# A change to a kernel

A Trainium2 kernel in raw Bass. Each change is traced through the code before it is run; then its result is given, and at the end why.

## The inputs

From the reference program:

~~~python
kernel_name = 'mk_gnn_resnorm_d2_gnn_r32_086d25'
~~~

The reference program's inputs, by name, type and shape:

~~~text
x: float32 [3125, 256]
src: int32 [53125]
dst: int32 [53125]
edge_attr_32: float32 [53125, 32]
edge_type_3: int32 [53125]
L0_gnn_w1q: float32 [256, 256]
L0_gnn_b1q: float32 [256]
L0_gnn_w1k: float32 [256, 256]
L0_gnn_b1k: float32 [256]
L0_gnn_w1v: float32 [256, 256]
L0_gnn_b1v: float32 [256]
L0_gnn_w1s: float32 [256, 256]
L0_gnn_b1s: float32 [256]
L0_gnn_g1: float32 [256]
L0_gnn_be1: float32 [256]
L0_gnn_w2q: float32 [256, 256]
L0_gnn_b2q: float32 [256]
L0_gnn_w2k: float32 [256, 256]
L0_gnn_b2k: float32 [256]
L0_gnn_w2v: float32 [256, 256]
L0_gnn_b2v: float32 [256]
L0_gnn_w2s: float32 [256, 256]
L0_gnn_b2s: float32 [256]
L0_gnn_g2: float32 [256]
L0_gnn_be2: float32 [256]
L1_gnn_W: float32 [3, 3, 256, 256]
L1_gnn_root: float32 [3, 256, 256]
L1_gnn_bias: float32 [3, 256]
L1_gnn_nn_w: float32 [256, 32]
L1_gnn_nn_b: float32 [256]
~~~

## The kernel

This version passes the check below. Parts that the changes do not touch are left out, as marked.

~~~python
from contextlib import ExitStack
import concourse.bass as bass
from concourse import mybir
ALU = mybir.AluOpType
ACT = mybir.ActivationFunctionType
AX = mybir.AxisListType
F32 = mybir.dt.float32
BF16 = mybir.dt.bfloat16
I32 = mybir.dt.int32
P = 128
N, D = 3125, 256
E = 53125
# ... lines 13 to 15 left out
NREL = 3
W = 32
NW = -(-N // W)
NT = -(-N // P)
WPT = P // W
NWP = NT * WPT
NP = NT * P
NTAIL = N - (NT - 1) * P
T = (E + NW * (P - 1)) // P
U = 8
TU = 2 * U
Q = 4
QUADS = TU // Q
RL = 4
TRIPS = T // TU
PAIRS = T // 2
EP, EJ = 128, 416
# ... lines 33 to 38 left out
REC = 36
C_SRC, C_DL, C_SEG = ND, ND + 1, ND + 2
SEG = NREL * W
# ... lines 42 to 47 stand in the diff
DG = 5
HG, OG = 5, 4
# ... lines 50 to 56 stand in the diff
        self.sem, self.n = sem, 0
    def inc(self, instruction, by=1):
        instruction.then_inc(self.sem, by)
        self.n += by
        return self.n
def live(trip, u, lag):
    return not isinstance(trip, int) or 0 <= trip * U + u - lag < PAIRS
def run_steps(eng, lag, step):
    for u in range(U):
        step(0, u)
    with eng.Fori(1, TRIPS) as trip:
        for u in range(U):
# ... lines 69 to 74 stand in the diff
    return trip * (QUADS // 2) + u // 4
def wait_freed(eng, sem, value):
    if not isinstance(value, int) or value > 0:
        eng.wait_ge(sem, value)
def build(nc, a, out):
    ctx = ExitStack()
    with ctx:
        def sb(name, shape, dt):
            return ctx.enter_context(nc.sbuf_tensor(name, shape, dt))
        def sem(name):
            return ctx.enter_context(nc.semaphore(name))
        def dram(name, shape, dt=F32):
            return nc.dram_tensor(name, shape, dt, kind="Internal").ap()
        rec_d = dram("edge_records", (P * T, REC))
# ... lines 89 to 94 stand in the diff
        ones_b = sb("ones_b", [P, P], BF16)
        ones_f = sb("ones_f", [P, 1], F32)
        zeros_b = sb("zeros_b", [EP, CG * NW], BF16)
# ... lines 98 to 108 left out
        wts = sb("wts", [P, 2, 4, 2, D], F32)
# ... lines 110 to 114 left out
        bias_r = sb("bias_r", [P, 3, D], F32)
        nnw = sb("nnw", [P, 2, ND], F32)
        nnwt = sb("nnwt", [P, D], F32)
        ht_flat = sb("ht", [P, 2 * NP], F32)
        ht = ht_flat[:, :].rearrange("p (c n) -> p c n", c=2)
        REGION = 2 * NP + NWP * P + NWP * VW
        region = sb("region", [P, REGION], F32)
        at = 0
        st = region[:, 0:2 * NP].rearrange("p (c n) -> p c n", c=2)
        qblk = region[:, 2 * NP:2 * NP + NWP * P].rearrange("p (w c m) -> p w c m", c=2, m=2 * W)
        at = 2 * NP + NWP * P
        acc_flat = region[:, at:at + NWP * VW]
        acc = acc_flat.rearrange("p (w v) -> p w v", v=VW)
        chunk = region[:, at:at + 2 * UC * REC].rearrange("p (b t r) -> p b t r", b=2, r=REC)
        x1 = region[:, at:at + NT * D].rearrange("p (i f) -> p i f", f=D)
        racc = region[:, 0:2 * NREL * NP].rearrange("p (s n) -> p s n", n=NP)
        assert 2 * NREL * NP <= at and 2 * UC * REC <= NWP * VW and NT * D <= NWP * VW
        gring = sb("gring", [P, TU // 2, KVW], F32)
        gring_ht = ht_flat[:, 0:TU // 2 * KVW].rearrange("p (u k) -> p u k", k=KVW)
        gring_r = gring[:, :, :].rearrange("p u k -> p (u k)")[:, 0:TU * D].rearrange("p (u f) -> p u f", f=D)
        def kv_slot(i):
            return gring[:, i, :] if i < TU // 2 else gring_ht[:, i - TU // 2, :]
        xr = sb("xr", [P, 3, D], F32)
# ... lines 138 to 143 stand in the diff
        def sort_space(n, dt=F32):
            space = region[0:EP, sort_at[0]:sort_at[0] + n]
            sort_at[0] += n
# ... lines 147 to 154 left out
        assert sort_at[0] <= REGION
# ... lines 156 to 174 left out
        assert 2 * UC * ND <= behind
        behind += 2 * RL * (P + 1)
        dlt_out = ht_flat[:, behind:behind + T // 2].bitcast(BF16).rearrange("p (q e) -> p q e", e=P)
        behind += T // 2
        xs = ht_flat[:, behind:behind + 4 * (P + 1)].rearrange("p (s e) -> p s e", e=P + 1)
        behind += 4 * (P + 1)
        assert behind <= 2 * NP
        rings = sb("rings", [P, 2 * 4 * P + TU // 2 * 4 * W + Q * P + 2 * Q * P + 4 * P], F32)
        ring_at = [0]
        def ring_space(n):
            space = rings[:, ring_at[0]:ring_at[0] + n]
# ... lines 186 to 190 left out
        dlb = ring_space(Q * P).bitcast(BF16).rearrange("p (h m) -> p h m", h=2)
        mask = ring_space(2 * Q * P).rearrange("p (h t e) -> p h t e", h=2, t=Q)
        stage = rings[0:EP, 0:GU * CG * REC].rearrange("p (g c r) -> p g c r", g=GU, c=CG)
# ... lines 194 to 202 stand in the diff
        def ln_space(k):
            space = prod[:, :, :].rearrange("p s f -> p (s f)")[:, ln_at[0]:ln_at[0] + NT * k]
            ln_at[0] += NT * k
# ... lines 206 to 213 left out
        bank = [ctx.enter_context(nc.psum_tensor(f"bank{i}", [P, 512], F32)) for i in range(8)]
        s_edges = sem("s_edges")
        s_small = sem("s_small")
        s_wr = [sem(f"s_wr{l}") for l in range(3)]
# ... lines 218 to 240 left out
        s_g = [sem(f"s_g{i}") for i in range(U)]
# ... lines 242 to 251 left out
        s_h = sem("s_h")
        s_eat = [sem(f"s_eat{i}") for i in range(2)]
        s_oh, s_ew, s_prod, s_msg, s_sp, s_racc, s_rc = (sem(n) for n in ("s_oh", "s_ew", "s_prod", "s_msg", "s_sp", "s_racc", "s_rc"))
        s_clr = sem("s_clr")
        s_dn = sem("s_dn")
# ... lines 257 to 262 stand in the diff
        pool_n, vec_n = Count(s_pool), Count(s_vec)
        events = {}
        def event(name):
            if name not in events:
                events[name] = sem("e_" + name)
            return events[name]
        ROWSTEPS = 8
        NPROJ = [NT + 2 * 2 * NB + NT, 2 * 2 * NB + NT]
# ... lines 271 to 277 stand in the diff
            step(g.memset(ident[:, :], 0.0))
            step(g.memset(before[:, :], 1.0))
            step(g.memset(ones_b[:, :], 1.0))
# ... lines 281 to 287 left out
            step(g.memset(nnwt[:, :], 0.0))
            step(g.iota(iota_w[:, :, :], pattern=[[1, NW], [0, CG]], base=0, channel_multiplier=0,
                        allow_small_or_imprecise_dtypes=True))
            step(g.iota(iota_seg[:, :], pattern=[[1, SEG]], base=0, channel_multiplier=0,
                        allow_small_or_imprecise_dtypes=True))
            step(g.iota(iota_t, pattern=[[1, T]], base=0, channel_multiplier=0,
                        allow_small_or_imprecise_dtypes=True))
            step(g.iota(part_i[:, :], pattern=[[0, 1]], base=0, channel_multiplier=1))
# ... lines 296 to 298 left out
            step(g.affine_select(out=ident[:, :], in_=ident[:, :], compare_op=ALU.not_equal, fill=1.0,
                                 base=0, pattern=[[-1, P]], channel_multiplier=1))
            step(g.affine_select(out=before[:, :], in_=before[:, :], compare_op=ALU.is_gt, fill=0.0,
                                 base=0, pattern=[[1, EP]], channel_multiplier=-1))
# ... lines 303 to 328 left out
            def gather_layer(seq, rows, slot_rows, used, used_base):
                indices = seq * (1 + TRIPS * QUADS)
                def step(trip, u):
                    quad = u // 2
                    if u % 2 == 0:
                        g.wait_ge(s_idx, indices + 1 if isinstance(trip, int) else indices + 1 + (trip - 1) * QUADS + quad + 1)
                    if not isinstance(trip, int):
                        g.wait_ge(used, used_base + trip * U + u - U + 1)
                    elif seq == 1 and u == U // 2:
                        g.wait_ge(s_proj, sum(NPROJ))
                    g.sem_inc(s_gate)
                    for k in range(2):
                        i = 2 * u + k
                        g.indirect_dma_start(
                            out=slot_rows(i), out_offset=None, in_=rows,
                            in_offset=bass.IndirectOffsetOnAxis(ap=gidx[:, quad, i % Q:i % Q + 1], axis=0)).then_inc(s_g[u], 16)
                run_steps(g, 0, step)
            def divide(l):
                g.wait_ge(event("rden"), l + 1)
                for i in range(0, NWP, DG * WPT):
                    w = slice(i, i + DG * WPT)
                    g.tensor_tensor(acc[:, w, 0:HD], acc[:, w, 0:HD],
                                    rden[:, w].unsqueeze(2).to_broadcast([P, DG * WPT, HD]), ALU.mult).then_inc(event("divided"), 1)
            for l in range(2):
# ... lines 353 to 361 left out
                if l:
                    g.wait_ge(s_o, l * PAIRS)
# ... lines 364 to 368 left out
            g.memset(racc, 0.0).then_inc(s_clr, 1)
            g.memset(cnt_t[:, :], 0.0).then_inc(s_clr, 1)
            g.wait_ge(s_clr, 2)
            g.memset(eat, 1.0).then_inc(s_clr, 1)
            g.wait_ge(s_clr, 3)
            for l in range(3):
                if l == 0:
                    g.wait_ge(s_h, 16 * (NT // HG))
                else:
                    for i in range(4):
                        g.wait_ge(s_ho[l - 1][i], 16 * len(range(i, NT, 4)))
                g.wait_ge(s_o, 2 * PAIRS)
                if l:
                    g.wait_ge(s_prod, l * PAIRS)
                g.sem_inc(s_gate)
                gather_layer(2 + l, h_d[l], lambda i: gring_r[:, i, :], s_prod, l * PAIRS)
                if l < 2:
                    for i in range(NT):
                        g.wait_ge(s_dn, l * NT + i + 1)
                        g.memset(racc[:, :, i * P:(i + 1) * P], 0.0).then_inc(s_clr, 1)
# ... lines 389 to 393 left out
        def next_indices(copy, slot, r):
            copy(gidx[:, slot // 2, :], src_i[:, bass.ds((r + 1) * TU + slot // 2 * Q, Q)]).then_inc(s_idx, 1)
        def sync_program(sp):
# ... lines 397 to 403 left out
            for k in range(NUC):
                sp.dma_start(rec_v[:, k * UC:(k + 1) * UC, :], blank).then_inc(s_blank, 16)
            def weights(slot, k, w, done):
                sp.dma_start(wts[:, slot, k, :, :], w.rearrange("(c p) n -> p c n", p=P)).then_inc(done, 16)
# ... lines 408 to 415 left out
            for l in range(3):
                sp.dma_start(bias_r[:, l, :], a["L1_gnn_bias"][l, :].partition_broadcast(P)).then_inc(s_small, 16)
            sp.dma_start(nnw[:, :, :], a["L1_gnn_nn_w"].rearrange("(c p) j -> p c j", p=P)).then_inc(s_small, 16)
            sp.dma_start(nnwt[ND:ND + 1, :], a["L1_gnn_nn_b"].rearrange("(o f) -> o f", o=1)).then_inc(s_small, 16)
            def load_rows(i, sem_used, used):
# ... lines 421 to 425 left out
                sp.dma_start(xr[0:n, slot, :], a["x"][i * P:i * P + n, :]).then_inc(s_xr[slot], 16)
# ... lines 427 to 429 left out
            for l in range(2):
# ... lines 431 to 434 left out
                if l == 0:
                    for slot in range(GU):
                        sp.wait_ge(s_scat[slot], 16 * CG * GTRIPS)
                    for k in range(NUC):
# ... lines 439 to 441 left out
                        sp.dma_start(chunk[:, k % 2, :, :], rec_v[:, k * UC:(k + 1) * UC, :]).then_inc(s_chunk[k % 2], 16)
# ... lines 443 to 446 left out
                def step(trip, u):
                    t = trip * TU + 2 * u
                    if u % 2 == 0:
                        b = u // 2 % 2
                        wait_freed(sp, s_mask, (l * TRIPS + trip) * QUADS + u // 2 - 1)
                        sp.dma_start(dlb[:, b, :], dlt_d[bass.ds(t, Q), :].rearrange("t p -> (t p)")
                                     .partition_broadcast(P)).then_inc(s_dlb[b], 16)
                run_steps(sp, 0, step)
            sp.wait_ge(s_o, 2 * PAIRS)
# ... lines 456 to 461 left out
                load_relational(sp, l)
            for i in range(0, NT, HG):
# ... lines 464 to 482 stand in the diff
                        sp.dma_start(h_d[l + 1][i * P:(i + 1) * P, :], orow[:, i % 4, :]).then_inc(s_ho[l][i % 4], 16)
                    if l == 0:
                        load_relational(sp, 2)
            for i in range(0, NT - 1, OG):
                sp.wait_ge(s_ln, NT + i + OG)
                sp.dma_start(out[i * P:(i + OG) * P, :].rearrange("(i p) f -> p i f", p=P), x1[:, i:i + OG, :]).then_inc(s_out, 16)
            sp.wait_ge(s_ln, 2 * NT)
            sp.dma_start(out[(NT - 1) * P:N, :], x1[0:NTAIL, NT - 1, :]).then_inc(s_out, 16)
            sp.wait_ge(s_out, 16 * ((NT - 1) // OG + 1))
        def load_relational(sp, l):
# ... lines 493 to 496 left out
            for r in range(NREL):
                sp.dma_start(wts[:, l % 2, r, :, :], a["L1_gnn_W"][l, r, :, :].rearrange("(c p) n -> p c n", p=P))\
                    .then_inc(s_wr[l], 16)
            sp.dma_start(wts[:, l % 2, NREL, :, :], a["L1_gnn_root"][l, :, :].rearrange("(c p) n -> p c n", p=P))\
                .then_inc(s_wr[l], 16)
        def tensor_program(pe):
# ... lines 503 to 517 left out
            pe.transpose(bank[5][0:NW, 0:P], tend[:, :], ident[:, :]).then_inc(event("tend_c"), 1)
# ... lines 519 to 547 left out
            for l in range(2):
                project(pe, l)
                if l == 0:
# ... lines 551 to 562 left out
                    for q in range(T // P):
                        ins = pe.transpose(bank[4][:, q * P:(q + 1) * P], dl_f[:, q * P:(q + 1) * P], ident[:, :])
# ... lines 565 to 570 left out
                for j in range(NT):
                    pe.wait_ge(event("divided"), l * NT // DG + j // DG + 1)
                    if j >= 2:
                        pe.wait_ge(s_add, ADDS * (l * NT + j - 1))
                    for k in range(WPT):
                        ins = pe.transpose(bank[j % 2][0:HD, k * P:(k + 1) * P], acc[:, WPT * j + k, 0:HD], ident[:, :])
# ... lines 577 to 579 left out
            for i in range(NT):
                if i >= 2:
                    pe.wait_ge(s_add, ADDS * 2 * NT + i - 1)
# ... lines 583 to 600 stand in the diff
                    for k in range(WPT):
                        for r in range(NREL):
                            ins = pe.matmul(bank[7][k * W:(k + 1) * W, r * NT:(r + 1) * NT],
                                            ident[0:SEG, r * W:(r + 1) * W], cnt_t[:, k:NWP:WPT], start=True, stop=True)
                    ins.then_inc(event("cnt"), 1)
                for i in range(NT):
                    n = l * NT + i
# ... lines 608 to 632 stand in the diff
                if job >= 4:
                    pe.wait_ge(s_pev, job - 3)
                return bank[job % 4]
            if l == 0:
                for i in range(NT):
# ... lines 638 to 640 left out
                    for c in range(2):
                        ins = pe.transpose(b[:, c * P:(c + 1) * P], xr[:, slot, c * P:(c + 1) * P], ident[:, :])
# ... lines 643 to 645 left out
            for i in range(NT):
# ... lines 647 to 649 left out
                for kc in range(2):
                    ins = pe.matmul(b[:, :].rearrange("p (k n) -> p k n", k=2), ht[:, kc, i * P:(i + 1) * P],
# ... lines 652 to 664 left out
        def attention_tiles(pe, l):
            at = l * PAIRS
            def step(trip, u):
                if live(trip, u, LAG_S):
                    p, slot, r = tile_of(trip, u, LAG_S)
                    pe.wait_ge(s_qa, at + p + 1)
                    pe.wait_ge(s_qd, at + p + 1)
                    pe.wait_ge(s_kt, at + p + 1)
                    wait_freed(pe, s_top, 2 * (at + p - 1))
                    for k in range(2):
                        for c in range(2):
                            ins = pe.matmul(bank[2 + slot % 2][c * 2 * W:(c + 1) * 2 * W, k * P:(k + 1) * P],
                                            qs[:, 2 * (slot % RL) + k, c, :], kt[:, slot % 2, k, c * P:(c + 1) * P],
                                            start=True, stop=True)
                    ins.then_inc(s_sc, 1)
                if live(trip, u, 0):
                    p, slot, r = tile_of(trip, u, 0)
                    pe.wait_ge(s_g[slot], 32 * (l * TRIPS + r + 1))
                    wait_freed(pe, s_kt, at + p - 1)
                    for k in range(2):
                        for c in range(2):
                            ins = pe.transpose(bank[slot % 2][:, (2 * k + c) * P:(2 * k + c + 1) * P],
                                               kv_slot(2 * slot + k)[:, c * P:(c + 1) * P], ident[:, :])
                    ins.then_inc(s_ktp, 1)
                if live(trip, u, LAG_WT):
                    p, slot, r = tile_of(trip, u, LAG_WT)
                    pe.wait_ge(s_e, at + p + 1)
                    wait_freed(pe, s_es, at + p - 1)
                    for k in range(2):
                        ins = pe.transpose(bank[4 + slot % 2][:, k * P:(k + 1) * P], et[:, 2 * (slot % RL) + k, 0:P], ident[:, :])
                    ins.then_inc(s_ep, 1)
                if live(trip, u, LAG_O):
                    p, slot, r = tile_of(trip, u, LAG_O)
                    pe.wait_ge(s_es, at + p + 1)
                    wait_freed(pe, s_acc, 2 * (at + p - 1))
                    for k in range(2):
                        for h in range(HEADS):
                            ins = pe.matmul(bank[6 + slot % 2][h * W:(h + 1) * W, k * VW:(k + 1) * VW],
                                            es[:, slot % 2, k, h * W:(h + 1) * W],
                                            kv_slot(2 * slot + k)[:, D + h * VW:D + (h + 1) * VW], start=True, stop=True)
                    ins.then_inc(s_o, 1)
# ... lines 706 to 722 stand in the diff
                        pe.wait_ge(s_oh, QUADS * (l * TRIPS + r) + slot // 2 + 1)
                    pe.wait_ge(s_msg, at + p + 1)
                    wait_freed(pe, s_racc, 2 * (at + p - RL + 1))
                    b = bank[RL + slot % RL]
                    for k in range(2):
                        one = oh[:, slot // 2 % 2, 2 * (slot % 2) + k, :]
                        if l == 0:
                            pe.matmul(b[0:SEG, 4 * SEG + k:4 * SEG + k + 1], one, ones_f[:, :], start=True, stop=True)
                        for c in range(2):
# ... lines 732 to 738 stand in the diff
                g = trip * GU + slot
                if not isinstance(trip, int) or trip:
                    act.wait_ge(s_scat[slot], 16 * CG * trip)
# ... lines 742 to 744 left out
                else:
                    act.dma_start(stage[:, slot, :, 0:ND], ea_v[:, bass.ds(g * CG, CG), :]).then_inc(s_sea[slot], 16)
                act.wait_ge(s_row, ROWSTEPS * (g + 1))
                act.copy(stage[:, slot, :, ND:REC], meta[:, bass.ds(g * CG, CG), :]).then_inc(s_stage, 1)
                act.copy(stage_row[:, slot, :], row_e[:, bass.ds(g * CG, CG)]).then_inc(s_stage, 1)
            for slot in range(GU):
                staging(0, slot)
            with act.Fori(1, GTRIPS - 1) as trip:
# ... lines 753 to 756 left out
            for b in range(4 * NUC):
# ... lines 758 to 760 left out
                act.copy(eat_out[:, b % EO, :], bank[b % 4][:, :]).then_inc(s_eatc, 1)
                act.wait_ge(s_eatc, b + 1)
                act.dma_start(eat_d[b, :, :], eat_out[:, b % EO, :]).then_inc(s_eato[b % EO], 16)
            for l in range(2):
# ... lines 765 to 769 left out
                for nb in range(NB):
                    block = slice(nb * 512, min(NP, (nb + 1) * 512))
                    for c in range(2):
                        ins = act.activation(ht[:, c, block], st[:, c, block], ACT.Identity, bias=bn_t[:, c, 3:4],
                                             scale=bn_t[:, c, 2:3])
# ... lines 775 to 796 stand in the diff
            return qs[:, 2 * (slot % RL) + k, :, :], qblk[:, bass.ds(w, 1), :, :].rearrange("p o c m -> p (o c) m")
        def attention_acts(act, l):
            at = l * PAIRS
# ... lines 800 to 802 left out
            def step(trip, u):
                if live(trip, u, 0):
                    p, slot, r = tile_of(trip, u, 0)
                    if slot % 2 == 0:
                        pair_w.update(windows(mybir.EngineType.Activation, p, win_i, 1))
                    wait_freed(act, s_sc, at + p - RL + 1)
                    act.copy(*queries(slot, 0, pair_w[slot % 2][0])).then_inc(s_qa, 1)
                    act.wait_ge(s_ktp, at + p + 1)
                    if slot % 2:
                        next_indices(act.copy, slot, r)
                    wait_freed(act, s_sc, at + p - 1)
                    act.copy(kt[:, slot % 2, :, :].rearrange("p k m -> p (k m)"), bank[slot % 2][:, :]).then_inc(s_kt, 1)
                if live(trip, u, LAG_S):
                    p, slot, r = tile_of(trip, u, LAG_S)
                    wait_freed(act, s_acc, 2 * (at + p - RL + 1))
                    for k in range(2):
                        act.wait_ge(s_top, 2 * (at + p) + k + 1)
                        ins = act.activation(et[:, 2 * (slot % RL) + k, :], xs[:, 2 * (slot % 2) + k, :], ACT.Exp,
                                             bias=ntop[:, 2 * slot + k:2 * slot + k + 1], scale=-1.0)
                    ins.then_inc(s_e, 1)
                if live(trip, u, LAG_WT):
                    p, slot, r = tile_of(trip, u, LAG_WT)
                    act.wait_ge(s_ep, at + p + 1)
                    wait_freed(act, s_o, at + p - 1)
                    act.copy(es[:, slot % 2, :, :].rearrange("p k m -> p (k m)"), bank[4 + slot % 2][:, 0:2 * P]).then_inc(s_es, 1)
            run_steps(act, LAG_WT, step)
        def vector_program(v):
            def step(ins):
                return vec_n.inc(ins)
# ... lines 832 to 894 left out
            def rows_of(trip, slot):
# ... lines 896 to 904 left out
                v.tensor_tensor(rank[:, :, :], rank[:, :, :], onehot_w[:, slot, :, :], ALU.mult).then_inc(s_row, 1)
# ... lines 906 to 908 left out
                v.tensor_reduce(pos_f[:, :], rank[:, :, :], AX.X, ALU.add).then_inc(s_row, 1)
# ... lines 910 to 916 left out
                v.tensor_tensor(row_e[:, bass.ds(g * CG, CG)], pos_lo[:, :], pos_hi[:, :], ALU.bitwise_or).then_inc(s_row, 1)
# ... lines 918 to 929 left out
            tell("nnwt", v.tensor_copy(nnwt[0:ND, :], bank[7][0:ND, 0:D]))
            for l in range(2):
                projected(v, tell, l)
                if l == 0:
                    for k in range(NUC):
# ... lines 935 to 939 left out
                        for t, c in ((src_i, C_SRC), (dl_f, C_DL), (seg_f, C_SEG)):
                            v.tensor_copy(t[:, k * UC:(k + 1) * UC], chunk[:, k % 2, :, c]).then_inc(s_unv, 1)
# ... lines 942 to 957 left out
                for j in range(NT):
                    v.wait_ge(s_tr, l * NT + j + 1)
                    for k in range(ADDS):
                        o = st[k * HD:(k + 1) * HD, :, j * P:(j + 1) * P].rearrange("p c (w d) -> p c w d", d=W)
                        v.tensor_tensor(o, bank[j % 2][0:HD, :].rearrange("p (w c k d) -> p c k w d", c=2, k=2, d=W)[:, :, k, :, :],
                                        o, ALU.add).then_inc(s_add, 1)
# ... lines 964 to 981 left out
                for nb in range(NB):
                    block = ht[:, :, nb * 512:min(NP, (nb + 1) * 512)]
                    v.wait_ge(event("normed"), l * NB + nb + 1)
                    v.scalar_tensor_tensor(block, block, 0.1, block, ALU.mult, ALU.max).then_inc(event("leaky"), 1)
# ... lines 986 to 991 left out
            for i in range(NT):
                v.wait_ge(s_tr, 2 * NT + i + 1)
                v.wait_ge(s_x2[i % TU], 16 * (i // TU + 1))
                v.tensor_tensor(x1[:, i, :], bank[i % 2][:, 0:D], gring_r[:, i % TU, :], ALU.add).then_inc(s_add, 1)
# ... lines 996 to 1006 left out
            for l in range(3):
                related(v, l)
                if l == 0:
                    v.wait_ge(event("cnt"), 1)
                    step(v.tensor_scalar(inv_t[:, :, :].rearrange("p r i -> p (r i)"), bank[7][:, 0:NREL * NT], 1.0, None, ALU.max))
# ... lines 1012 to 1030 stand in the diff
                            ln_stats(i - 1)
                        if i > 1:
                            ln_aggregate(i - 2)
                        v.wait_ge(s_dv, STEPD * (n + 1))
                        residual = step(v.tensor_tensor(x1[:, i, :], x1[:, i, :], o, ALU.add))
# ... lines 1036 to 1040 left out
        def layer_norm(v, step, after, tell, n):
            after()
            tell("ln_var", v.tensor_scalar(ln_sd[:, :, 0], ln_mv[:, :, 1], EPS, None, ALU.add))
# ... lines 1044 to 1046 left out
            for i in range(NT):
                v.tensor_scalar(x1[:, i, :], x1[:, i, :], ln_mv[:, i, 0:1], ln_sd[:, i, 1:2], ALU.subtract, ALU.mult)\
                    .then_inc(s_ln, 1)
        def projected(v, tell, l):
# ... lines 1051 to 1058 left out
            for i in range(NT):
# ... lines 1060 to 1065 left out
                v.tensor_tensor(kvrow[:, i % 2, D:].rearrange("p (h v) -> p h v", v=VW)[:, :, 0:HD],
                                bank[job % 4][:, D:2 * D].rearrange("p (h v) -> p h v", v=HD),
                                bias_kv[:, l, 1, :].rearrange("p (h v) -> p h v", v=HD), ALU.add).then_inc(s_pev, 1)
                job += 1
            if l:
                first_indices(v)
                v.wait_ge(s_idx, 1 + TRIPS * QUADS + 1)
# ... lines 1073 to 1095 left out
        def attended(v, l):
# ... lines 1097 to 1104 left out
            def new_top(p, slot, r, k):
                i = 2 * slot + k
                x = xs[:, 2 * (slot % 2) + k, :]
                if k == 0:
                    if slot % 2 == 0:
                        v.wait_ge(s_mask, QUADS * (l * TRIPS + r) + slot // 2 + 1)
# ... lines 1111 to 1113 left out
                v.tensor_tensor_reduce(x[:, 0:P], bank[2 + slot % 2][:, k * P:(k + 1) * P],
                                       mask[:, slot // 2 % 2, 2 * (slot % 2) + k, :],
                                       1.0, x[:, P:P + 1], ALU.add, ALU.min, ntop[:, i:i + 1]).then_inc(s_top, 1)
            def add_sums(p, slot, k):
# ... lines 1118 to 1121 left out
                v.scalar_tensor_tensor(o, o, et[:, 2 * (slot % RL) + k, P:P + 1],
                                       bank[6 + slot % 2][:, k * VW:(k + 1) * VW], ALU.mult, ALU.add).then_inc(s_acc, 1)
            def step(trip, u):
                scored, summed = live(trip, u, LAG_S), live(trip, u, LAG_ACC)
                ps, slot_s, rs = tile_of(trip, u, LAG_S)
                pa, slot_a, ra = tile_of(trip, u, LAG_ACC)
                if live(trip, u, 0):
                    p, slot, r = tile_of(trip, u, 0)
                    if slot % 2 == 0:
                        query_w.update(windows(mybir.EngineType.DVE, p, win_i, 1))
                    wait_freed(v, s_sc, at + p - RL + 1)
                    v.tensor_copy(*queries(slot, 1, query_w[slot % 2][1])).then_inc(s_qd, 1)
                if summed and slot_a % 2 == 0:
                    pair_w.update(windows(mybir.EngineType.DVE, pa, win_v, VW))
                if scored:
                    if slot_s == 0:
                        v.tensor_copy(restart_t[:, :], restart[:, bass.ds(rs * TU, TU)]).then_inc(s_rst, 1)
                        v.wait_ge(s_rst, l * TRIPS + rs + 1)
                    wait_freed(v, s_e, at + ps - 1)
                    old_top(ps, slot_s, 0)
                if summed:
                    add_sums(pa, slot_a, 0)
                if scored:
                    new_top(ps, slot_s, rs, 0)
                if summed:
                    add_sums(pa, slot_a, 1)
                if scored:
                    old_top(ps, slot_s, 1)
                if u % 2 == 0 and live(trip, u, 0):
                    b = u // 2 % 2
                    v.wait_ge(s_dlb[b], 16 * (quads_before(l * TRIPS + trip, u) + 1))
                    v.tensor_scalar(mask[:, b, :, :].rearrange("p t e -> p (t e)"), dlb[:, b, :], part_dl[:, 0:1], MASKED,
                                    ALU.not_equal, ALU.mult).then_inc(s_mask, 1)
                if scored:
                    new_top(ps, slot_s, rs, 1)
            run_steps(v, LAG_ACC, step)
# ... lines 1158 to 1164 stand in the diff
                    v.tensor_tensor(oh[:, b, :, :],
                                    seg_f[:, bass.ds(trip * TU + 2 * u, Q)].unsqueeze(2).to_broadcast([P, Q, SEG]),
                                    iota_seg[:, :].unsqueeze(1).to_broadcast([P, Q, SEG]), ALU.is_equal).then_inc(s_oh, 1)
# ... lines 1168 to 1176 stand in the diff
                if live(trip, u, LAG_RACC):
                    p, slot, r = tile_of(trip, u, LAG_RACC)
                    b = bank[RL + slot % RL]
                    v.wait_ge(s_sp, at + p + 1)
                    if slot % 2 == 0:
                        pair_w.update(windows(mybir.EngineType.DVE, p, win_i, 1))
                    for k, w in enumerate(pair_w[slot % 2]):
                        if l == 0:
                            wait_freed(v, s_rc, 2 * (at + p) + k)
                            c = cnt_t[:, bass.ds(w, 1)]
                            v.tensor_tensor(c, c, b[0:SEG, 4 * SEG + k:4 * SEG + k + 1], ALU.add).then_inc(s_rc, 1)
                        wait_freed(v, s_racc, 2 * (at + p) + k)
                        if l and k == 0 and isinstance(trip, int) and p == 0:
                            v.wait_ge(s_clr, 3 + l * NT)
# ... lines 1191 to 1198 stand in the diff
            gpsimd_program(g)
        @block.sync
        def _(sp):
# ... lines 1202 to 1224 left out
~~~

## The check

Each version is built for the chip and then run in the instruction-level simulator with its race detector on. The run must end, and the outputs must be finite and agree with the reference within bounds. A version can fail by a data race, a semaphore race, a deadlock, NaN or inf, wrong values, a read of memory that it has not written, or a refusal by the build. The simulator fills memory that was never written with NaN and refuses most reads of bytes that still belong to an earlier tile.

## Change 1, to the kernel above

~~~diff
--- before.py
+++ after.py
@@ -42,6 +42,7 @@
 KVW = D + HEADS * VW
 UC = 64
 PADS = 16
+ER = 4
 NUC = T // UC
 EO = 8
 NB = -(-NP // 512)
@@ -50,7 +51,7 @@
 EPS = 1e-5
 SCALE = HD ** -0.5
 MASKED, RESTART, KEEP = 1e30, 1e29, -1e30
-assert UC % PADS == 0 and P * PADS <= N and NT % HG == 0 and NT % DG == 0 and (NT - 1) % OG == 0
+assert 0 < NT < TRIPS and UC % PADS == 0 and P * PADS <= N and NT % HG == 0 and NT % DG == 0 and (NT - 1) % OG == 0
 assert EW == EJ - 1 and 0 < ELAST < EP and G % GU == 0 and T == TRIPS * TU and G == GTRIPS * GU and NWP > NW and T % P == 0
 class Count:
     def __init__(self, sem):
@@ -69,6 +70,17 @@
             step(trip, u)
     for u in range(lag):
         step(TRIPS, u)
+def run_node_steps(eng, lag, step):
+    for u in range(U):
+        step(0, u, True)
+    with eng.Fori(1, NT) as trip:
+        for u in range(U):
+            step(trip, u, True)
+    with eng.Fori(NT, TRIPS) as trip:
+        for u in range(U):
+            step(trip, u, False)
+    for u in range(lag):
+        step(TRIPS, u, False)
 def tile_of(trip, u, lag):
     return trip * U + (u - lag), (u - lag) % U, trip if u >= lag else trip - 1
 def quads_before(trip, u):
@@ -89,6 +101,7 @@
         eat_d = dram("edge_attr_T", (TRIPS, P, QUADS * P))
         dlt_d = dram("node_in_window_T", (T, P), BF16)
         kv_d = [dram(f"kv_rows{l}", (NP, KVW)) for l in range(2)]
+        ew_d = dram("edge_weights", (PAIRS, P, 2 * D))
         h_d = [dram(f"h_rows{l}", (NP, D)) for l in range(3)]
         ident = sb("ident", [P, P], F32)
         before = sb("before", [EP, EP], BF16)
@@ -138,6 +151,9 @@
         rows = sb("rows", [P, 2 * KVW], F32)
         kvrow = rows[:, :].rearrange("p (s k) -> p s k", s=2)
         orow = rows[:, 0:4 * D].rearrange("p (s f) -> p s f", s=4)
+        ewst = rows[:, 0:4 * D].rearrange("p (s f) -> p s f", s=2)
+        hrow, hts = xr[:, 0, :], xr[:, 1, :].rearrange("p (c n) -> p c n", c=2)
+        base = ht_flat[:, :].rearrange("p (i f) -> p i f", f=D)
         assert 4 * D <= 2 * KVW
         gidx = sb("gidx", [P, QUADS, Q], I32)
         sort_at = [at]
@@ -194,9 +210,12 @@
         stage_row = rings[0:EP, GU * CG * REC:GU * CG * (REC + 1)].bitcast(I32).rearrange("p (g c) -> p g c", g=GU)
         ring_at = [0]
         eat = ring_space(2 * Q * P).rearrange("p (h t e) -> p h t e", h=2, t=Q)
+        eat_flat = rings[:, 0:2 * Q * P].rearrange("p (s f) -> p s f", s=2)
         oh = ring_space(2 * Q * SEG).rearrange("p (h t s) -> p h t s", h=2, t=Q)
         prod = ring_space(2 * 2 * D).rearrange("p (s f) -> p s f", s=2)
         msg = ring_space(2 * 2 * D).rearrange("p (s f) -> p s f", s=2)
+        def ew_slot(i):
+            return eat_flat[:, i, :] if i < 2 else ewst[:, i - 2, :]
         cnt_t = ring_space(NWP)[0:SEG, :]
         inv_t = ring_space(NREL * NT).rearrange("p (r i) -> p r i", i=NT)
         ln_at = [0]
@@ -257,6 +276,12 @@
         s_dv = sem("s_dv")
         s_htp = sem("s_htp")
         s_ht = sem("s_ht")
+        s_hrow = sem("s_hrow")
+        s_root = sem("s_root")
+        s_base = sem("s_base")
+        s_ewc = sem("s_ewc")
+        s_ewo = [sem(f"s_ewo{i}") for i in range(2)]
+        s_ewl = [sem(f"s_ewl{i}") for i in range(ER)]
         s_ho = [[sem(f"s_ho{l}_{i}") for i in range(4)] for l in range(2)]
         s_ln = sem("s_ln")
         s_out = sem("s_out")
@@ -271,7 +296,8 @@
         LAG_S, LAG_WT, LAG_O, LAG_ACC = 1, 2, 3, 4
         LAG_SUM, LAG_RACC = 1, 2
         ADDS = 2
-        STEPD = 4
+        STEPD = NREL
+        U_ROWS, U_ROOT, U_BASE = 2, 4, 6
         def gpsimd_program(g):
             def step(ins):
                 return pool_n.inc(ins)
@@ -464,19 +490,45 @@
                 sp.wait_ge(s_ln, i + HG)
                 sp.dma_start(h_d[0][i * P:(i + HG) * P, :].rearrange("(i p) f -> p i f", p=P), x1[:, i:i + HG, :]).then_inc(s_h, 16)
             for l in range(3):
-                def step(trip, u):
-                    if u % 2:
-                        return
+                def attributes(trip, u):
                     quad = u // 2
-                    wait_freed(sp, s_ew, l * PAIRS + trip * U + u - 2)
+                    wait_freed(sp, s_ew, trip * U + u - 2)
                     sp.dma_start(eat[0:ND, quad % 2, :, :],
                                  eat_d[bass.ds(trip, 1), :, quad * P:(quad + 1) * P]
                                  .rearrange("o (q j) e -> (o j) q e", q=Q)).then_inc(s_eat[quad % 2], 16)
+                def store_weights(trip, u):
+                    p, slot, r = tile_of(trip, u, 1)
+                    sp.wait_ge(s_ewc, p + 1)
+                    sp.dma_start(ew_d[bass.ds(p, 1), :, :].rearrange("o p f -> (o p) f"), ewst[:, slot % 2, :])\
+                        .then_inc(s_ewo[slot % 2], 16)
+                def load_weights(trip, u):
+                    p = trip * U + u
+                    wait_freed(sp, s_prod, l * PAIRS + p - ER + 1)
+                    sp.dma_start(ew_slot(u % ER), ew_d[bass.ds(p, 1), :, :].rearrange("o p f -> (o p) f"))\
+                        .then_inc(s_ewl[u % ER], 16)
+                def step(trip, u, nodes):
+                    if l == 0:
+                        if u % 2 == 0 and live(trip, u, 0):
+                            attributes(trip, u)
+                        if live(trip, u, 1):
+                            store_weights(trip, u)
+                    else:
+                        load_weights(trip, u)
+                    if nodes and u == 0:
+                        wait_freed(sp, s_htp, l * NT + trip)
+                        sp.dma_start(hrow, h_d[l][bass.ds(trip * P, P), :]).then_inc(s_hrow, 16)
                 if l == 0:
                     sp.wait_ge(s_clr, 3)
+                    sp.wait_ge(s_h, 16 * (NT // HG))
                     for i in range(EO):
                         sp.wait_ge(s_eato[i], 16 * 4 * NUC // EO)
-                run_steps(sp, 0, step)
+                else:
+                    for i in range(4):
+                        sp.wait_ge(s_ho[l - 1][i], 16 * len(range(i, NT, 4)))
+                    for i in range(2):
+                        sp.wait_ge(s_ewo[i], 16 * PAIRS // 2)
+                    sp.wait_ge(s_ew, PAIRS)
+                run_node_steps(sp, 1 if l == 0 else 0, step)
                 if l < 2:
                     for i in range(NT):
                         sp.wait_ge(s_dv, STEPD * (l * NT + i + 1))
@@ -583,18 +635,14 @@
                 for c in range(2):
                     ins = pe.transpose(bank[i % 2][:, c * P:(c + 1) * P], ht[:, c, i * P:(i + 1) * P], ident[:, :])
                 ins.then_inc(s_tr, 1)
-            for i in range(NT):
-                pe.wait_ge(s_ln, i + 1)
-                features(pe, i, x1[:, i, :], i)
             for l in range(3):
-                pe.wait_ge(s_ht, NT * (l + 1))
                 if l == 0:
                     pe.wait_ge(event("nnwt"), 1)
                     pe.wait_ge(s_clr, 3)
                 else:
                     pe.wait_ge(s_dv, STEPD * l * NT)
+                pe.wait_ge(s_wr[l], 16 * (NREL + 1))
                 relation_tiles(pe, l)
-                pe.wait_ge(s_wr[l], 16 * (NREL + 1))
                 pe.wait_ge(s_racc, (l + 1) * T)
                 if l == 0:
                     pe.wait_ge(s_rc, T)
@@ -608,25 +656,12 @@
                     if n >= 2:
                         pe.wait_ge(s_dv, STEPD * (n - 1))
                     b = 2 * (n % 2)
-                    for r in range(-1, NREL):
-                        o = bank[b + (r + 1) // 2][:, (r + 1) % 2 * D:((r + 1) % 2 + 1) * D]
+                    for r in range(NREL):
+                        o = bank[b + r // 2][:, r % 2 * D:(r % 2 + 1) * D]
                         for c in range(2):
-                            lhs = ht[:, c, i * P:(i + 1) * P] if r < 0 else \
-                                racc[:, c * NREL + r, i * P:(i + 1) * P]
-                            ins = pe.matmul(o, lhs, wts[:, l % 2, r if r >= 0 else NREL, c, :], start=c == 0, stop=c == 1)
+                            ins = pe.matmul(o, racc[:, c * NREL + r, i * P:(i + 1) * P], wts[:, l % 2, r, c, :],
+                                            start=c == 0, stop=c == 1)
                     ins.then_inc(s_dn, 1)
-                    if l < 2 and i:
-                        pe.wait_ge(s_dv, STEPD * n)
-                        features(pe, i - 1, orow[:, (i - 1) % 4, :], (l + 1) * NT + i - 1)
-                if l < 2:
-                    pe.wait_ge(s_dv, STEPD * (l + 1) * NT)
-                    features(pe, NT - 1, orow[:, (NT - 1) % 4, :], (l + 1) * NT + NT - 1)
-        def features(pe, i, rows, n):
-            if n >= 2:
-                pe.wait_ge(s_ht, n - 1)
-            for c in range(2):
-                ins = pe.transpose(bank[4 + n % 2][:, c * P:(c + 1) * P], rows[:, c * P:(c + 1) * P], ident[:, :])
-            ins.then_inc(s_htp, 1)
         def project(pe, l):
             job = sum(NPROJ[:l])
             def free(job):
@@ -706,17 +741,30 @@
             run_steps(pe, LAG_O, step)
         def relation_tiles(pe, l):
             at = l * PAIRS
-            def step(trip, u):
-                if live(trip, u, 0):
+            def step(trip, u, nodes):
+                if l == 0 and live(trip, u, 0):
                     p, slot, r = tile_of(trip, u, 0)
                     b = slot // 2 % 2
                     if slot % 2 == 0:
-                        pe.wait_ge(s_eat[b], 16 * (quads_before(l * TRIPS + r, slot) + 1))
-                    wait_freed(pe, s_prod, at + p - RL + 1)
+                        pe.wait_ge(s_eat[b], 16 * (quads_before(r, slot) + 1))
+                    wait_freed(pe, s_prod, p - 1)
+                    wait_freed(pe, s_ewc, p - 1)
                     for k in range(2):
-                        ins = pe.matmul(bank[slot % RL][:, k * D:(k + 1) * D], eat[:, b, 2 * (slot % 2) + k, :], nnwt[:, :],
+                        ins = pe.matmul(bank[slot % 2][:, k * D:(k + 1) * D], eat[:, b, 2 * (slot % 2) + k, :], nnwt[:, :],
                                         start=True, stop=True)
                     ins.then_inc(s_ew, 1)
+                if nodes and u == U_ROWS:
+                    pe.wait_ge(s_hrow, 16 * (l * NT + trip + 1))
+                    wait_freed(pe, s_ht, l * NT + trip)
+                    for c in range(2):
+                        ins = pe.transpose(bank[2][:, c * P:(c + 1) * P], hrow[:, c * P:(c + 1) * P], ident[:, :])
+                    ins.then_inc(s_htp, 1)
+                if nodes and u == U_ROOT:
+                    pe.wait_ge(s_ht, l * NT + trip + 1)
+                    wait_freed(pe, s_base, l * NT + trip)
+                    for c in range(2):
+                        ins = pe.matmul(bank[3][:, 0:D], hts[:, c, :], wts[:, l % 2, NREL, c, :], start=c == 0, stop=c == 1)
+                    ins.then_inc(s_root, 1)
                 if live(trip, u, LAG_SUM):
                     p, slot, r = tile_of(trip, u, LAG_SUM)
                     if slot % 2 == 0:
@@ -732,7 +780,7 @@
                             ins = pe.matmul(b[:, (2 * k + c) * SEG:(2 * k + c + 1) * SEG],
                                             msg[:, slot % 2, (2 * k + c) * P:(2 * k + c + 1) * P], one, start=True, stop=True)
                     ins.then_inc(s_sp, 1)
-            run_steps(pe, LAG_SUM, step)
+            run_node_steps(pe, LAG_SUM, step)
         def scalar_program(act):
             ea_v = a["edge_attr_32"][0:EP * EW, :].rearrange("(p j) c -> p j c", p=EP)
             def staging(trip, slot, cut=False):
@@ -775,22 +823,23 @@
                     ins.then_inc(event("normed"), 1)
             act.wait_ge(event("ln_var"), 1)
             act.activation(ln_sd[:, :, 1], ln_sd[:, :, 0], ACT.Sqrt).then_inc(event("ln_std"), 1)
-            def copy_features(i, n):
-                act.wait_ge(s_htp, n + 1)
-                act.copy(ht[:, :, i * P:(i + 1) * P], bank[4 + n % 2][:, 0:2 * P].rearrange("p (c n) -> p c n", c=2))\
-                    .then_inc(s_ht, 1)
-            for i in range(NT):
-                copy_features(i, i)
             for l in range(3):
-                def relation_step(trip, u):
+                def relation_step(trip, u, nodes):
                     p, slot, r = tile_of(trip, u, 0)
+                    if l == 0:
+                        act.wait_ge(s_ew, p + 1)
+                        if not isinstance(trip, int) or slot >= 2:
+                            act.wait_ge(s_ewo[slot % 2], 16 * (r * (U // 2) + slot // 2))
+                        act.copy(ewst[:, slot % 2, :], bank[slot % 2][:, :]).then_inc(s_ewc, 1)
                     act.wait_ge(s_prod, l * PAIRS + p + 1)
                     wait_freed(act, s_sp, l * PAIRS + p - 1)
                     act.activation(msg[:, slot % 2, :], prod[:, slot % 2, :], ACT.Relu).then_inc(s_msg, 1)
-                run_steps(act, 0, relation_step)
-                if l < 2:
-                    for i in range(NT):
-                        copy_features(i, (l + 1) * NT + i)
+                    if nodes and u == U_ROWS:
+                        n = l * NT + trip
+                        act.wait_ge(s_htp, n + 1)
+                        wait_freed(act, s_root, n)
+                        act.copy(hts[:, :, :], bank[2][:, 0:2 * P].rearrange("p (c n) -> p c n", c=2)).then_inc(s_ht, 1)
+                run_node_steps(act, 0, relation_step)
             act.wait_ge(event("ln_var"), 2)
             act.activation(ln_sd[:, :, 1], ln_sd[:, :, 0], ACT.Sqrt).then_inc(event("ln_std"), 1)
         def queries(slot, k, w):
@@ -1012,19 +1061,20 @@
                     after()
                     step(v.reciprocal(inv_t[:, :, :], inv_t[:, :, :]))
                     after()
+                v.wait_ge(s_base, (l + 1) * NT)
                 for i in range(NT):
                     n = l * NT + i
                     b = 2 * (n % 2)
                     v.wait_ge(s_dn, n + 1)
                     if l < 2 and i >= 4:
                         v.wait_ge(s_ho[l][i % 4], 16 * (i // 4))
-                        v.wait_ge(s_htp, (l + 1) * NT + i - 3)
                     o = orow[:, i % 4, :]
-                    v.tensor_tensor(o, bank[b][:, 0:D], bias_r[:, l, :], ALU.add).then_inc(s_dv, 1)
                     for r in range(NREL):
-                        p = bank[b + (r + 1) // 2][:, (r + 1) % 2 * D:((r + 1) % 2 + 1) * D]
-                        v.wait_ge(s_dv, STEPD * n + r + 1)
-                        v.scalar_tensor_tensor(o, p, inv_t[:, r, i:i + 1], o, ALU.mult, ALU.add).then_inc(s_dv, 1)
+                        p = bank[b + r // 2][:, r % 2 * D:(r % 2 + 1) * D]
+                        if r:
+                            v.wait_ge(s_dv, STEPD * n + r)
+                        v.scalar_tensor_tensor(o, p, inv_t[:, r, i:i + 1], o if r else base[:, i, :], ALU.mult, ALU.add)\
+                            .then_inc(s_dv, 1)
                     if l == 2:
                         if i:
                             v.wait_ge(s_vec, residual)
@@ -1158,7 +1208,7 @@
         def related(v, l):
             at = l * PAIRS
             pair_w = {}
-            def step(trip, u):
+            def step(trip, u, nodes):
                 if u % 2 == 0 and live(trip, u, 0):
                     b = u // 2 % 2
                     wait_freed(v, s_sp, at + trip * U + u - 2)
@@ -1168,9 +1218,12 @@
                 if live(trip, u, 0):
                     p, slot, r = tile_of(trip, u, 0)
                     v.wait_ge(s_g[slot], 32 * ((2 + l) * TRIPS + r + 1))
-                    v.wait_ge(s_ew, at + p + 1)
+                    if l == 0:
+                        v.wait_ge(s_ew, p + 1)
+                    else:
+                        v.wait_ge(s_ewl[slot % ER], 16 * (((l - 1) * TRIPS + r) * (U // ER) + slot // ER + 1))
                     wait_freed(v, s_msg, at + p - 1)
-                    v.tensor_tensor(prod[:, slot % 2, :], bank[slot % RL][:, :],
+                    v.tensor_tensor(prod[:, slot % 2, :], bank[slot % 2][:, :] if l == 0 else ew_slot(slot % ER),
                                     gring_r[:, 2 * slot:2 * slot + 2, :].rearrange("p k f -> p (k f)"), ALU.mult).then_inc(s_prod, 1)
                     if slot % 2:
                         next_indices(v.tensor_copy, slot, r)
@@ -1191,8 +1244,12 @@
                         o = racc[:, :, bass.ds(w * W, W)]
                         v.tensor_tensor(o, o, b[:, 2 * k * SEG:2 * (k + 1) * SEG].rearrange("p (s d) -> p s d", d=W), ALU.add)\
                             .then_inc(s_racc, 1)
+                if nodes and u == U_BASE:
+                    v.wait_ge(s_root, l * NT + trip + 1)
+                    v.tensor_tensor(base[:, bass.ds(trip, 1), :].rearrange("p o f -> p (o f)"), bank[3][:, 0:D], bias_r[:, l, :],
+                                    ALU.add).then_inc(s_base, 1)
             first_indices(v)
-            run_steps(v, LAG_RACC, step)
+            run_node_steps(v, LAG_RACC, step)
         block = ctx.enter_context(nc.Block())
         @block.gpsimd
         def _(g):
~~~

### Trace

1. The hunks in order.
- Constants: `ER = 4`, and an assert `0 < NT < TRIPS`.
- `run_node_steps` splits the trips at NT.
- DRAM `ew_d` is added.
- Views: `ewst` over `rows[:, 0:4 * D]`, `hrow`/`hts` over `xr` slots 0 and 1, `base` over `ht_flat`, `eat_flat` over the eat ring, and `ew_slot`.
- Ten new semaphores; `STEPD` becomes NREL = 3.
- SP: attributes only in layer 0, `store_weights`, `load_weights`, a `hrow` load per node tile.
- PE: `features` removed, `s_wr` wait moved up, transposes to bank 2, root product to bank 3, edge weights in banks 0 and 1, three dense products.
- ACT: `copy_features` removed; `ewst` and `hts` copies added.
- DVE: dense part starts from `base`, its `s_htp` wait is gone; prod reads a PSUM bank or `ew_slot`; `base` is written at `U_BASE`.

2. Numbers. N = 3125 gives NT = 25, NTAIL = 53, NW = 98, NWP = 100, NP = 3200. T = 65571 // 128 = 512, TRIPS = 32, PAIRS = 256, QUADS = 4. The assert 0 < 25 < 32 holds. `base` needs 25·256 = 6400 words and `ht_flat` has 2·3200 = 6400. `eat_flat` is 2·512 words over 2·Q·P = 1024. `ewst` is 2·512 words, equal to 4·D. No new SBUF is taken. The full semaphore count sits partly in omitted lines, so it cannot be formed.

3. Does `run_node_steps` cover the same trips? It runs trip 0, then 1..24, then 25..31, then the lag steps at trip 32, each pair once. For the SP lag of 1, `step(32, 0, False)` has `live(32, 0, 0)` false (256 < 256) and stores pair 255, slot 7. The DVE `pair_w` entry is refreshed on every even slot, so slot 7 at u = 1 uses the one made at u = 0. This closes.

4. PE lost `pe.wait_ge(s_ht, NT * (l + 1))`. Can the first matmul into bank 0 meet DVE still reading bank 0 for `x1`? PE waits `s_eat[0]`, whose DMA is issued after SP waited `s_h` at 80 and `s_ln` up to 25; the `s_ln` increments follow DVE's bank reads. Ordered through SP. The new writes to banks 2 and 3 come at u = 2 and u = 4, after that wait.

5. Banks 2 and 3 inside the loop. Transposes of tile n wait `s_ht` ≥ n, so ACT has read tile n−1 out of bank 2. The root product waits `s_ht` ≥ n+1 and `s_base` ≥ n, so DVE has read bank 3. ACT's write to `hts` waits `s_root` ≥ n. `hrow` is reloaded after `s_htp` ≥ n. Across layers PE first waits `s_dv` at 75·l, so dense reads of banks 0..3 are over. Conversely dense products follow `s_racc` at (l+1)·512, whose last DVE increments come after the last `s_base` (trip 24). All of these hold.

6. Deadlock at trip 0, layer 0: SP loads quad 0, then `hrow`. PE does weights 0 and 1; at u = 2 it transposes. ACT copies `hts` after message 2, which needs `s_sp` ≥ 1 only. PE at u = 4 waits `s_ht` 1, having issued sums through pair 2. DVE at u = 6 waits `s_root`, issued at u = 4. Attributes for u = 2 wait `s_ew` ≥ 0, for u = 4 ≥ 2. A middle trip: at trip 10, u = 0, SP waits `s_htp` ≥ 10, met at trip 9, u = 2. No cycle appears.

7. Weight handoff. ACT copies pair p into `ewst[:, slot % 2, :]`. Before reuse it waits `s_ewo[slot % 2]` at 16·(4r + slot // 2): pair 2 waits 16, pair 8 waits 64 and pair 255 waits 16·127. That proves the store of pair p−2. After pair 255 the proven stores run to 253; those of 254 and 255 are not waited by ACT.

8. Loads in layer 1. SP waits `s_ewo[i]` at 16·128 and `s_ew` ≥ 256, so `ew_d` is complete and `eat` is free. It also waits all of `s_ho[0]`, so slots 2 and 3 (which share `orow`) are free. Pair p waits `s_prod` ≥ 256·l + p − 3; for layer 2, p = 0 that is 509, i.e. pair 252's read of slot 0 is done. DVE waits `s_ewl` at 16·(((l−1)·32 + r)·2 + slot // 4 + 1): 16, then 32 at slot 4, matching one load each. Each increment is gated by `s_prod`, so no early count arises.

9. Who else touches `rows` in layer 0? `orow = rows[:, 0:4 * D]` is the same bytes as `ewst`: `orow` 0 and 1 are `ewst` slot 0, and 2 and 3 are slot 1. The dense part writes `o = orow[:, i % 4, :]`. Its waits at l = 0, i = 0 are `s_base` ≥ 25 and `s_dn` ≥ 1; the `s_ho` wait applies only for `i >= 4`. Is that write ordered after the stores of pairs 254 and 255, which read `ewst` slots 0 and 1?

10. Follow the chain behind `s_dn` 1. PE waits `s_wr[0]`, `s_racc` 512 and `s_rc` 512. `s_racc` comes from DVE after `s_sp`, from PE after `s_msg`, from ACT after `s_ewc` 256. ACT's last `s_ewo` waits prove pairs 252 and 253 only (step 7). SP issues store 255 in the tail step after `sp.wait_ge(s_ewc, p + 1)`, and nothing SP does after that feeds DVE before i = 0: its next act is to wait `s_dv` at 3. The first wait for stores 254 and 255 on their own semaphores is `sp.wait_ge(s_ewo[i], 16 * PAIRS // 2)` at the start of layer 1, after `orow` was overwritten.

11. So DVE's write to `orow[:, 0, :]` is unordered with the DMA read of `ewst[:, 0, :]` by store 254, and `orow[:, 2, :]` with store 255. DMA issue is no completion: the Trainium skill's DMA page makes the completion semaphore the ordering available. The gap of time (sums, count products, the dense tile) makes a wrong value unlikely, but no semaphore orders it. The omitted SP lines in `load_relational` cannot help, as PE alone waits on `s_wr[0]`, due before the relation tiles and hence before these stores.

12. Remaining places. At l = 1 and l = 2, DVE's `orow` writes follow its own `s_ewl` waits, and those loads follow `s_ho` of the former layer. `base` at l = 1 is rewritten by DVE after its wait on `s_root`, and PE's root products of that layer follow `s_dv` at 75, so the earlier reads are over; the read waits `s_base` at (l+1)·25. The new DVE operands are legal: one PSUM tensor and one SBUF tensor at most, output fp32. Matmul operands `hts` and `wts` are SBUF, output 256 columns in one bank.

13. Weighing: counts, banks and progress close; one pair of accesses stays open, the last two `ewst` stores against the first `orow` writes at the end of layer 0. It is unordered on every schedule, so a happens-before detector should report it. The forecast is a data race in SBUF, with a small chance that the detector judges by actual overlap only.

Verdict before the run: it fails with a data race (chance of passing: 13 in 100).

### Result

The version failed with a data race.

~~~text
PsumBankConflict: PSUM bank conflict (core 0): Activation READ(bank0) and the earlier DVE READ(bank0) both use PSUM bank 0, partitions 0-31, and nothing orders them: the earlier instruction is DVE instruction #6504 and engine Activation is only synchronized with DVE instructions through #6501.
Prior Instruction I-11390 : DVE TensorTensor wait:S[s_ew]>=1 out=[dt.float32@rings_set+1792:[[4096, 128], [1, 512]]] in=[dt.float32@bank0_set:[[512, 128], [1, 512]], dt.float32@gring_set:[[4128, 128], [1, 512]]] op=AluOpType.mult  update:S[s_prod]++1
Current Instruction I-7645 : ACT TensorCopy wait:S[s_ew]>=1 out=[dt.float32@rows_set:[[1032, 128], [1, 512]]] in=[dt.float32@bank0_set:[[512, 128], [1, 512]]]  update:S[s_ewc]++1
~~~

## Trying a fix

The message names two reads of bank 0 at pair 0: DVE's multiply into `prod` and ACT's TensorCopy into `ewst`. Both wait only for `s_ew` >= 1, so PE's matmul releases both together. The new `act.copy(ewst[:, slot % 2, :], bank[slot % 2][:, :])` stands before ACT's `s_prod` wait and set this off. Two engines may not use one bank and quadrant at once, reads included. The same happens at every pair of layer 0, in banks 0 and 1. One reader must follow the other; ACT needs `s_prod` anyway for its message, so that wait moves ahead of the copy. The other race, found in steps 9 to 11, also needs a wait: DVE must have both `s_ewo` totals before its first `orow` write.

~~~diff
--- before.py
+++ after.py
@@ -827,10 +827,9 @@
                 def relation_step(trip, u, nodes):
                     p, slot, r = tile_of(trip, u, 0)
+                    act.wait_ge(s_prod, l * PAIRS + p + 1)
                     if l == 0:
-                        act.wait_ge(s_ew, p + 1)
                         if not isinstance(trip, int) or slot >= 2:
                             act.wait_ge(s_ewo[slot % 2], 16 * (r * (U // 2) + slot // 2))
                         act.copy(ewst[:, slot % 2, :], bank[slot % 2][:, :]).then_inc(s_ewc, 1)
-                    act.wait_ge(s_prod, l * PAIRS + p + 1)
                     wait_freed(act, s_sp, l * PAIRS + p - 1)
                     act.activation(msg[:, slot % 2, :], prod[:, slot % 2, :], ACT.Relu).then_inc(s_msg, 1)
@@ -1063,4 +1062,7 @@
                     after()
                 v.wait_ge(s_base, (l + 1) * NT)
+                if l == 0:
+                    for i in range(2):
+                        v.wait_ge(s_ewo[i], 16 * PAIRS // 2)
                 for i in range(NT):
                     n = l * NT + i
~~~

`s_prod` at p + 1 follows DVE's read, which itself waited for `s_ew`, so ACT reads the bank last; PE already waits for both readers before pair p + 2. DVE's product never needs ACT's copy of the same pair, so no cycle forms. Each `s_ewo` ends at 16·128, and SP issues stores 254 and 255 before it waits for dense steps. The main risk is a further conflict in left-out lines that the early stop hid. Chance of passing: 80 in 100.

The patched version passed the check.

The run confirms that the patched version passes the check; it was not run on a chip. The patch cures the bank fault, giving up the start of ACT's copy before DVE's product of the same pair. No run tested the `s_ewo` hunk alone, so it is not proven. "Both wait only for `s_ew` >= 1" is false: DVE's product also follows its wait on `s_g[slot]`.

## Why change 1 failed

The rule comes from the message and the Trainium skill's PSUM page alike: two engines on one bank and quadrant must be ordered, reads against reads included. Before the change DVE alone read the weight banks in the relation loop, and PE waited `s_prod` before refilling them. A chip would be harmed if the reads overlap: that page measures ScalarE-read with VectorE-read raising the error, with mostly wrong data.

The trace in hindsight. The forecast was right, but by a wrong cause: steps 9 to 11 decided it on `orow` against the last `ewst` stores.

Step 13 is false: "counts, banks and progress close; one pair of accesses stays open". Banks 0 and 1 were open too. Step 5 traced banks 2 and 3, and step 7 took ACT's copy without asking who else reads its source.

Step 12's "one PSUM tensor and one SBUF tensor at most" is also false: in layers 1 and 2 the `prod` product takes two SBUF tensors, `ew_slot(slot % ER)` and `gring_r`. Both start at partition 0, and this has no part in the failure.

Step 6 is false where it says that message 2 "needs `s_sp` ≥ 1 only": ACT reaches it after waits for `s_ew` 3, `s_ewo[0]` 16 and `s_prod` 3 too. None of these needs ACT's first `hts` copy, so they close no cycle.

The second fault stands by the printed lines, though no run reported it: at pair 254 ACT waits 16·127 on `s_ewo[0]`, one store short. The patched version lacks it, since DVE there waits `16 * PAIRS // 2` = 2048 on both `s_ewo` before writing `orow`.

To carry over. When a change adds a second reader of one PSUM bank and quadrant on another engine, check that a semaphore orders the two readers with each other, not only each with the writer.
